# A change to a kernel

A Trainium2 kernel in raw Bass. Each change is traced through the code before it is run; then its result is given, and at the end why.

## The inputs

The reference program's inputs, by name, type and shape:

~~~text
x: float32 [8, 256, 128]
ctx_1024: float32 [8, 256, 128]
mask_BxSxS2_bf1: bool [8, 256, 256]
L0_attn_mem: float32 [64, 128]
L0_attn_wq: float32 [128, 128]
L0_attn_wk: float32 [128, 128]
L0_attn_wv: float32 [128, 128]
L0_attn_wo: float32 [128, 128]
L0_attn_w1: float32 [512, 128]
L0_attn_b1: float32 [512]
L0_attn_w2: float32 [128, 512]
L0_attn_b2: float32 [128]
L0_attn_lin1: float32 [128, 128]
L0_attn_lin2: float32 [128, 128]
L0_attn_alpha: float32 []
L0_attn_theta: float32 []
L0_xattn_wq: float32 [128, 128]
L0_xattn_bq: float32 [128]
L0_xattn_wk: float32 [128, 128]
L0_xattn_bk: float32 [128]
L0_xattn_wv: float32 [128, 128]
L0_xattn_bv: float32 [128]
L0_xattn_wo: float32 [128, 128]
L0_xattn_bo: float32 [128]
L0_ffn_router_w: float32 [8, 128]
L0_ffn_w1: float32 [8, 128, 512]
L0_ffn_w2: float32 [8, 512, 128]
L1_attn_W_Q: float32 [128, 128]
L1_attn_W_K: float32 [128, 128]
L1_attn_W_V: float32 [128, 128]
L1_xattn_igate_w: float32 [8, 384]
L1_xattn_igate_b: float32 [8]
L1_xattn_fgate_w: float32 [8, 384]
L1_xattn_fgate_b: float32 [8]
L1_xattn_out_w: float32 [128]
L1_ffn_gate_w: float32 [8, 128]
L1_ffn_gate_b: float32 [8]
L1_ffn_expert_w: float32 [8, 128, 128]
L1_ffn_expert_b: float32 [8, 128]
~~~

## The kernel

This version passes the check below. Parts that the changes do not touch are left out, as marked.

~~~python
from contextlib import ExitStack
import concourse.bass as bass
from concourse import mybir
F32 = mybir.dt.float32
BF16 = mybir.dt.bfloat16
U8 = mybir.dt.uint8
U32 = mybir.dt.uint32
ALU = mybir.AluOpType
ACT = mybir.ActivationFunctionType
AX = mybir.AxisListType
P = 128
B, S, D = 8, 256, 128
NB = 2
STEPS = B // NB
T = NB * S
NC = T // P
QC = S // P
M = 64
KW = M + S
HID = 512
FC = HID // P
# ... lines 22 to 25 left out
E = 8
# ... lines 27 to 39 left out
class Signal:
    def __init__(self, sem, per=1, primed=0, extra=0):
        self.sem, self.per, self.primed, self.extra = sem, per, primed, extra
    def count(self, step):
        return self.per + (self.extra if is_first(step) else 0)
    def at(self, step, n=None):
        n = self.count(step) if n is None else n
        return self.sem, self.before(step)[1] + n
    def before(self, step):
        return self.sem, step * self.per + self.primed + (0 if is_first(step) else self.extra)
    def prime(self, eng):
        eng.sem_inc(self.sem, self.primed)
def is_first(step):
    return isinstance(step, int) and step == 0
# ... lines 54 to 59 left out
    def link(self, ins, apart=None):
        self.n += 1
        ins.then_inc(self.links.sem, 1)
        if apart:
            wait_apart(self.eng, apart, *self.links.at(self.step, self.n))
        else:
            self.eng.wait_ge(*self.links.at(self.step, self.n))
# ... lines 67 to 74 left out
def decoder_kernel(nc, a, out, parts_dram):
    with ExitStack() as ctx:
        def sb(name, shape, dt=F32, scope=ctx):
            return scope.enter_context(nc.sbuf_tensor(name, shape, dt))
        def signal(name, per=1, primed=0, extra=0):
            return Signal(ctx.enter_context(nc.semaphore(name)), per, primed, extra)
        bank = [ctx.enter_context(nc.psum_tensor(f"bank{i}", [P, 512], F32)) for i in range(8)]
# ... lines 82 to 85 left out
        w1T_new = sb("w1T_new", [P, HID])
        w2T_new = sb("w2T_new", [P, FC, P])
        b1 = sb("b1", [P, FC])
# ... lines 89 to 93 left out
        moe_w1 = sb("moe_w1", [P, E, HID])
# ... lines 95 to 106 left out
        ident = sb("ident", [P, P])
# ... lines 108 to 116 left out
        row_sel = sb("row_sel", [96, P], BF16)
# ... lines 118 to 120 left out
        seen = sb("seen", [P, E])
# ... lines 122 to 125 left out
        hT = sb("hT", [P, FC, T + M])
        first_loaded = signal("first_loaded")
        load_w = signal("load_w")
# ... lines 129 to 131 left out
        masks_made = signal("masks_made", 11)
        sums_zero = signal("sums_zero")
        dve_pro = signal("dve_pro", 3)
# ... lines 135 to 144 left out
        k_copied_too = signal("k_copied_too", 2)
        NU = NB * QC
        MU_C = NB * H2
        scores_a = signal("scores_a", NU, extra=1)
        max_a = signal("max_a", NU, extra=1)
        exp_a = signal("exp_a", NU, extra=1)
        norm_a = signal("norm_a", NU, extra=1)
        pT_a = signal("pT_a", NU, extra=1)
        pTa_copied = signal("pTa_copied", NU, extra=1)
        pTb_copied = signal("pTb_copied", NU, extra=1)
        pv_a = signal("pv_a", NU, extra=1)
        oT_copied = signal("oT_copied", 1, extra=1)
# ... lines 157 to 175 stand in the diff
        SR = 2 * DH1 * len(TERMS)
        ones16 = sb("ones16", [NB * H2, S])
        neg_pm = sb("neg_pm", [96, 2, S], BF16)
        fb_parts = sb("fb_parts", [96, E * P], BF16)
        stacks = ExitStack()
        q_stack = sb("q_stack", [SR, H1 // 2, T], BF16, scope=stacks)
        k_stack = sb("k_stack", [SR, H1 // 2, 2, T], BF16, scope=stacks)
        v_aug = sb("v_aug", [P, NC, H1, 32], scope=stacks)
        neg_max = sb("neg_max", [96, 2, S], BF16, scope=stacks)
        x_in = sb("x_in", [P, NC, P], scope=stacks)
        xT_in = sb("xT_in", [P, T], scope=stacks)
        ctxT = sb("ctxT", [P, T], scope=stacks)
# ... lines 188 to 326 left out
        dve_c1 = counted_on(dve_a, 28)
# ... lines 328 to 331 left out
        scope_a = ExitStack()
        xin = sb("xin", [P, NB, KW], scope=scope_a)
        xtok = sb("xtok", [P, NC + 1, P], scope=scope_a)
        qT_mem = sb("qT_mem", [P, M], scope=scope_a)
        kpad = sb("kpad", [P, H0, NB, KW], scope=scope_a)
        stats = sb("stats", [P, 2, 16], scope=scope_a)
        oT = sb("oT", [P, T + M], scope=scope_a)
        vT_mem = sb("vT_mem", [P, M], scope=scope_a)
        eT = sb("eT", [P, T + M], scope=scope_a)
        etok = sb("etok", [P, NC + 1, P], scope=scope_a)
        w1T = sb("w1T", [P, HID], scope=scope_a)
        w2 = sb("w2", [P, HID], scope=scope_a)
        w2T = sb("w2T", [P, FC, P], scope=scope_a)
        no_rows = sb("no_rows", [P, SLOTS], scope=scope_a)
# ... lines 346 to 355 stand in the diff
        probs = sb("probs", [P, 2, H0, KB], scope=stage)
        probsT_a = sb("probsT_a", [P, 2, H0 * P], scope=stage)
        probsT_b = sb("probsT_b", [WIN, 2, H0 * P], scope=stage)
        stage.close()
        stage = ExitStack()
        th = sb("th", [P, 2, HID], scope=stage)
        ht = sb("ht", [P, 2, HID], scope=stage)
        sl = sb("sl", [P, 2, HID], scope=stage)
        dz = sb("dz", [P, 2, HID], scope=stage)
        stage.close()
        scope_a.close()
        scope_b = ExitStack()
        Xm = sb("Xm", [P, NC, P], scope=scope_b)
# ... lines 369 to 464 left out
        gi, gf, gl, cs, ga, pm, gm = (hT[0:NB * H2, k, half * S:(half + 1) * S] for k in range(FC) for half in range(2) if (k, half) != (FC - 1, 1))
# ... lines 466 to 481 left out
        def chunks(i):
            return NC + (1 if is_first(i) else 0)
# ... lines 484 to 493 left out
            return bank[6 + n % 2]
        pe_first = {5: 0, 7: 1, 8: 2, 9: 3, 12: 4, 14: 5}
        act_first = {3: 0, 6: 1, 7: 2, 8: 3, 10: 4, 12: 5, 15: 6}
        dve_first = {0: 0, 5: 1, 8: 2, 10: 3, 14: 4}
        def k_bank(n):
            return bank[6 + n % 2] if n < 20 else bank[4 + n % 4]
        first_w = [(w[n][:], a[n]) for n in square[:3]] + [
            (xin[:, 0, 0:M], a["L0_attn_memT"]),
            (xin[:, 1, 0:M], a["L0_attn_memT"]),
        ]
        loads_w = [(w[n][:], a[n]) for n in square[3:]] + [
            (w1T[:], a["L0_attn_w1T"]), (w2[:], a["L0_attn_w2"]),
# ... lines 506 to 512 stand in the diff
        ]
        late_w = [
            (router[:], a["L0_ffn_router_wT"]),
            (moe_w1[:], a["L0_ffn_w1"].rearrange("e d f -> d e f")),
            (moe_w2[:], a["L0_ffn_w2"].rearrange("e (k p) d -> p e k d", p=P)),
            (x_bq[:], a["L0_xattn_bq"].unsqueeze(1)), (x_bk[:], a["L0_xattn_bk"].unsqueeze(1)),
            (x_bv_rows[:], a["L0_xattn_bv"].partition_broadcast(P)),
            (x_bo_rows[:], a["L0_xattn_bo"].partition_broadcast(P)),
            (out_w_rows[:], a["L1_xattn_out_w"].partition_broadcast(P)),
            (ffn_gw[:], a["L1_ffn_gate_wT"]),
            (ffn_gb_rows[:], a["L1_ffn_gate_b"].partition_broadcast(P)),
            (ffn_w[:], a["L1_ffn_expert_wT"]),
            (ffn_b[:], a["L1_ffn_expert_b"].rearrange("e o -> (e o)").unsqueeze(0)),
        ]
        for row, gate_name in ((0, "igate"), (32, "fgate")):
            for b in range(NB):
                r = slice(row + H2 * b, row + H2 * (b + 1))
                late_w.append((gates_b[r, :], a[f"L1_xattn_{gate_name}_b"].unsqueeze(1)))
                late_w.append((gates_w[:, b, :, r], a[f"L1_xattn_{gate_name}_wT"].rearrange("(j p) e -> p j e", p=P)))
        late_loaded = signal("late_loaded")
# ... lines 533 to 535 left out
        def _(sp):
            for dst, src in first_w:
                sp.dma_start(dst, src).then_inc(first_loaded.sem, 16)
            def load_xin(i):
                sp.dma_start(xin[:, :, M:KW], a["xT"][:, bass.ds(i * T, T)].rearrange("d (b t) -> d b t", b=NB)).then_inc(xin_loaded.sem, 16)
# ... lines 541 to 543 left out
            for dst, src in loads_w:
                sp.dma_start(dst, src).then_inc(load_w.sem, 16)
# ... lines 546 to 574 left out
            def stack_k(i):
                sp.wait_ge(*k_saved.at(i))
                for s in range(2):
                    for r, (_, part) in enumerate(TERMS):
                        lo = (2 * r + s) * DH1
                        sp.dma_start(k_stack[lo:lo + DH1, :, s, :], of_heads(0, part)[DH1 * s:DH1 * (s + 1)]).then_inc(k_stacked.sem, 16)
            def stack_q(i):
                for j in range(3):
                    sp.wait_ge(*q_saved[j].at(i))
                    for r in [r for r, term in enumerate(TERMS) if term[0] == j]:
                        sp.dma_start(q_stack[2 * DH1 * r:2 * DH1 * (r + 1)], of_heads(1, j)).then_inc(q_stacked.sem, 16)
# ... lines 586 to 618 left out
            def load_kpad2(i):
                for h in range(H2):
                    r = slice(DH2 * h, DH2 * h + DH2)
# ... lines 622 to 651 left out
        def _(pool):
# ... lines 653 to 658 left out
            pool.memset(ident[:], 0.0)
            pool.memset(window[:], 0.0)
            made.link(pool.memset(mem_mask[:], 0.0))
            select(made, ident[:], ALU.not_equal, 1.0, 0, [[-1, P]], 1)
            select(made, mem_mask[:], ALU.is_ge, NEG, 0, [[-1, M]], 1)
            select(made, window[:], ALU.is_gt, NEG, 0, [[1, KB]], -1)
            select(made, window[:], ALU.is_ge, NEG, WIN, [[-1, KB]], 1)
            made.close()
            pool.memset(ones[:], 1.0).then_inc(const_ready.sem, 1)
            pool.memset(future_b[:], 0.0)
            pool.memset(past_b[:], 0.0)
            pool.memset(before_b[:], 1.0)
            pool.memset(head_sel[:], 0.0)
            pool.memset(row_sel[:], 0.0)
            pool.memset(eps[:], EPS)
# ... lines 674 to 680 stand in the diff
            made.link(pool.memset(ones_b[:], 1.0))
            pool.memset(v_aug[:, :, :, DH1:DH1 + 1], 1.0)
            select(made, future_b[:], ALU.is_ge, NEG, 0, [[-1, P]], 1)
            select(made, past_b[:], ALU.is_ge, NEG, 0, [[1, P]], -1)
            select(made, before_b[:], ALU.is_gt, 0.0, 0, [[1, P]], -1)
            for part in range(3):
                rows = slice(32 * part, 32 * part + H1)
                select(made, head_sel[rows], ALU.not_equal, 1.0, 0, [[-1, H1], [0, P]], 1)
                select(made, row_sel[32 * part:32 * part + 1], ALU.not_equal, 1.0, 0, [[0, P]], 1)
            made.link(pool.tensor_copy(ident_b[:], ident[:]))
            made.close()
            def residual(i):
                pool.wait_ge(*x_norm_h.at(i))
                pool.tensor_tensor(x_res[:], X1, x_bo_rows[:].unsqueeze(1).to_broadcast([P, NC, P]), ALU.add).then_inc(x_plus.sem, 1)
            def split_k(i):
                pool.wait_ge(*kh_ready.at(i))
                pool_chain = Chain(pool, pool_b, i)
                pool_chain.link(pool.tensor_tensor(kr[:], kf[:], k_parts[:, 0, :], ALU.subtract), passed)
                pool_chain.link(pool.tensor_copy(k_parts[:, 1, :], kr[:]))
                pool.tensor_tensor(k_parts[:, 2, :], kr[:], k_parts[:, 1, :], ALU.subtract).then_inc(k_parts_ready.sem, 1)
# ... lines 701 to 759 left out
        def _(pe):
            pe.wait_ge(first_loaded.sem, 16 * len(first_w))
            pe.matmul(bank[1][:, 0:M], w["L0_attn_wqT"][:], xin[:, 0, 0:M], start=True, stop=True)
            pe.matmul(bank[1][:, M:2 * M], w["L0_attn_wkT"][:], xin[:, 0, 0:M], start=True, stop=True).then_inc(mem_qk.sem, 1)
# ... lines 764 to 766 left out
            def swa_and_gradients(i):
                nu, last_c = chunks(i), chunks(i) - 1
                pe.wait_ge(*xin_loaded.at(i))
                pe.matmul(bank[5][:], w["L0_attn_wqT"][:], xin[:, :, M:KW], start=True, stop=True)
                pe.matmul(bank[6][:], w["L0_attn_wkT"][:], xin[:, :, M:KW], start=True, stop=True).then_inc(qk_ready.sem, 1)
                for b in range(NB):
                    for j, (k0, n) in enumerate([(0, P), (P, P), (2 * P, M)]):
                        last = pe.matmul(v_banks[b][0:n, j * P:(j + 1) * P], xin[:, b, k0:k0 + n],
# ... lines 775 to 792 left out
                def transposes(u):
# ... lines 794 to 798 left out
                        pe.wait_ge(*pTb_copied.at(i, u))
                    wait_apart(pe, passed, *norm_a.at(i, u + 1))
                    s = u % 2
                    for h in range(H0):
                        if c is None:
                            last = pe.transpose(bank[3][0:M, h * P:h * P + M], probs[0:M, s, h, 0:M], ident[0:M, 0:M])
                        else:
                            pe.transpose(bank[3][:, h * P:(h + 1) * P], probs[:, s, h, 0:P], ident[:])
                            last = pe.transpose(bank[4][0:WIN, h * P:(h + 1) * P], probs[:, s, h, P:KB], ident[:])
                    last.then_inc(pT_a.sem, 1)
                def outputs(u):
                    b, c = units[u]
                    s = u % 2
# ... lines 812 to 818 stand in the diff
                            last = pe.matmul(bank[1][r, 0:M], vtok[0:M, 0, 0, r], probsT_a[0:M, s, h * P:h * P + M], start=True, stop=True)
                    else:
                        cols = slice((b * QC + c) * P, (b * QC + c + 1) * P)
                        for h, r in heads:
                            pe.matmul(bank[7][r, cols], vtok[:, b, c, r], probsT_a[:, s, h * P:(h + 1) * P], start=True, stop=False)
                        for h, r in heads:
                            last = pe.matmul(bank[7][r, cols], vtok[0:WIN, b, c + 1, r], probsT_b[:, s, h * P:(h + 1) * P], start=False, stop=True)
                    last.then_inc(pv_a.sem, 1)
                scores(0)
                if not is_first(i):
                    pe.wait_ge(*grads_added.before(i))
                scores(1)
                for u in range(nu):
# ... lines 832 to 835 left out
                    if u == 0:
                        pe.wait_ge(load_w.sem, 16 * len(loads_w))
                    elif u < FC:
                        pe.wait_ge(*z_copied.at(i, u))
                    if u < FC:
                        pe.matmul(bank[1][:], w1T[:, u * P:(u + 1) * P], xin[:, :, M:KW], start=True, stop=True).then_inc(zT_a.sem, 1)
# ... lines 842 to 844 left out
                if is_first(i):
                    pe.matmul(bank[2][:, 0:M], w["L0_attn_woT"][:], oT[:, T:T + M], start=True, stop=True).then_inc(swa_ready.sem, 1)
                    for k in range(FC):
                        last = pe.matmul(bank[1][:, M * (k + 1):M * (k + 2)], w1T[:, k * P:(k + 1) * P], xin[:, 0, 0:M], start=True, stop=True)
                    last.then_inc(zT_a.sem, 1)
                pe.wait_ge(*hT_a.at(i))
                for k in range(FC):
                    last = pe.matmul(bank[3][:], w2T[:, k, :], hT[:, k, 0:T], start=(k == 0), stop=(k == FC - 1))
                if is_first(i):
                    for k in range(FC):
                        last = pe.matmul(bank[4][:, 0:M], w2T[:, k, :], hT[:, k, T:T + M], start=(k == 0), stop=(k == FC - 1))
                last.then_inc(pred_a.sem, 1)
                pe.wait_ge(*e_ready.at(i))
                for c in range(NC):
                    last = pe.transpose(bank[7][:, c * P:(c + 1) * P], eT[:, c * P:(c + 1) * P], ident[:])
                if is_first(i):
                    last = pe.transpose(bank[1][0:M, 0:P], eT[:, T:T + M], ident[:])
                last.then_inc(eT_tr.sem, 1)
                pe.wait_ge(*vT_copied.at(i))
                pe.wait_ge(*etok_copied.at(i))
                def z_and_dh(c):
                    n = P if c < NC else M
                    zb, db = zd_banks(c)
                    if c >= 3:
# ... lines 869 to 879 stand in the diff
                for c in range(last_c + 1):
                    n, s = (P if c < NC else M), c % 2
                    pe.wait_ge(*dz_ready.at(i, c + 1))
                    pe.matmul(bank[0][:], xtok[0:n, c, :], dz[0:n, s], start=(c == 0), stop=(c == last_c))
                    for k in range(FC):
                        pe.matmul(bank[1][:, k:k + 1], dz[0:n, s, k * P:(k + 1) * P], ones[0:n, 0:1],
                                  start=(c == 0 and k == 0), stop=(c == last_c), skip_group_check=True)
                    pe.matmul(bank[1][:, FC:FC + 1], etok[0:n, c, :], ones[0:n, 0:1], start=False, stop=(c == last_c), skip_group_check=True)
                    pe.matmul(bank[3][:], etok[0:n, c, :], ht[0:n, s], start=(c == 0), stop=(c == last_c)).then_inc(grads_ready.sem, 1)
                    if c + 3 <= last_c:
                        z_and_dh(c + 3)
            swa_and_gradients(0)
# ... lines 892 to 894 left out
            for k in range(FC):
                last = pe.transpose(bank[4][:, k * P:(k + 1) * P], grad2[:, k * P:(k + 1) * P], ident[:])
            last.then_inc(upd_pe.sem, 1)
            def head(i, n):
# ... lines 899 to 908 left out
                if n == 5:
                    pe.wait_ge(*g_ready.at(i, 1))
                    for k in range(FC):
                        last = pe.matmul(bank[1][:], w2T_new[:, k, :], hT[:, k, 0:T], start=(k == 0), stop=(k == FC - 1))
# ... lines 913 to 916 left out
                if n == 7:
                    pe.wait_ge(*merged.at(i))
                    for c in range(NC):
                        last = pe.transpose(bank[1][:, c * P:(c + 1) * P], g1[:, c * P:(c + 1) * P], ident[:])
                    last.then_inc(merged_tr.sem, 1)
                if n == 8:
                    for c in range(NC):
                        pe.wait_ge(*x_norm_h.at(i, c + 1))
                        last = pe.transpose(bank[1][:, c * P:(c + 1) * P], X1[:, c, :], ident[:])
# ... lines 926 to 938 left out
            def mix(i, following):
# ... lines 940 to 943 left out
                def scores_q(n):
# ... lines 945 to 947 left out
                    for c in range(QC):
                        last = pe.matmul(q_bank(n)[:, c * S:(c + 1) * S],
                                         q_stack[:, h // 2, b * S + c * P:b * S + (c + 1) * P],
                                         k_stack[:, h // 2, h % 2, b * S:(b + 1) * S], start=True, stop=True)
                    last.then_inc(s_ready.sem, 1)
                def maxima_T(m):
# ... lines 954 to 956 left out
                    for c in range(QC):
                        last = pe.transpose(bank[3][0:8, c * P:(c + 1) * P], mx[:, c, 8 * (m % 2):8 * (m % 2) + 8], ident[:])
                    last.then_inc(mx_tr.sem, 1)
                def scores_k(n):
# ... lines 961 to 971 left out
                    for c in range(QC):
                        dst = k_bank(n)[:, c * S:(c + 1) * S]
                        pe.matmul(dst, k_stack[:, h // 2, h % 2, b * S + c * P:b * S + (c + 1) * P],
                                  q_stack[:, h // 2, b * S:(b + 1) * S], start=True, stop=False)
                        pe.matmul(dst, ident_b[:], add_k[:, b * QC + c, :], start=False, stop=False)
                        last = pe.matmul(dst, head_sel[:, h % 8, :], neg_max[:, (n // 8) % 2, :], start=False, stop=True)
                    last.then_inc(sT_ready.sem, 1)
                def values(b, g):
# ... lines 980 to 982 left out
                    for c in range(QC):
                        for j in range(4):
                            last = pe.matmul(bank[0][32 * j:32 * j + 32, (g % 2) * S:(g % 2 + 1) * S],
                                             v_aug[:, b * QC + c, 4 * g + j, :], pT[:, g % 2, j, c, :],
                                             start=(c == 0), stop=(c == QC - 1))
                    last.then_inc(pv_ready.sem, 1)
                def outputs_T(b):
# ... lines 990 to 992 left out
                    for g in range(G):
                        for c in range(QC):
                            last = pe.transpose(bank[2 + c][:, g * P:(g + 1) * P], o_heads[:, g, c * P:(c + 1) * P], ident[:])
# ... lines 996 to 1025 left out
                for c in range(NC):
                    last = pe.transpose(bank[0][:, c * P:(c + 1) * P], o_tok_m[:, c, :], ident[:])
# ... lines 1028 to 1034 left out
                for b in range(NB):
                    for c in range(QC):
                        pe.wait_ge(*x_norm_m.at(i, b * QC + c + 1))
                        last = pe.transpose(bank[7 - b][:, c * P:(c + 1) * P], Xm[:, b * QC + c, :], ident[:])
# ... lines 1039 to 1052 left out
            def experts():
                def to_columns(e):
                    pe.wait_ge(*rows_loaded[e % 2].at(e // 2))
                    for half in range(2):
                        if e > 0:
                            pe.wait_ge(*rowsT_ready.at(e - 1, half + 1))
                        for t in range(TILES // 2):
                            last = pe.transpose(bank[half][:, t * ROWS:(t + 1) * ROWS], rows[0:ROWS, e % 2, half * (TILES // 2) + t, :], ident[0:ROWS, 0:ROWS])
# ... lines 1061 to 1092 left out
            def first(i, n):
                par = i % 2
                if n == 0:
# ... lines 1096 to 1098 left out
                    for c in range(NC):
                        pe.wait_ge(*norm_1.at(i, c + 1))
                        last = pe.transpose(bank[0][:, c * P:(c + 1) * P], X[:, par, c, :], ident[:])
# ... lines 1102 to 1124 left out
                if n == 4:
                    for b in range(NB):
                        pe.wait_ge(*aexp_ready.at(i, b + 1))
                        for j in range(3):
                            last = pe.transpose(bank[b][:, j * P:(j + 1) * P], ap[:, b, j, :], ident[:])
# ... lines 1130 to 1141 left out
                if n == 6:
                    for c in range(NC):
                        pe.wait_ge(*norm_1.at(i, NC + c + 1))
                        last = pe.transpose(bank[0][:, c * P:(c + 1) * P], X[:, par, c, :], ident[:])
# ... lines 1146 to 1149 left out
                if n == 8:
                    wait_apart(pe, passed, *pm_ready.at(i))
                    for c in range(QC):
                        pe.transpose(bank[0][:, c * GR:(c + 1) * GR], ga[:, c * P:(c + 1) * P], ident[0:GR, 0:GR])
                    for c in range(QC):
                        last = pe.transpose(bank[0][:, (QC + c) * GR:(QC + c + 1) * GR], gm[:, c * P:(c + 1) * P], ident[0:GR, 0:GR])
# ... lines 1156 to 1162 left out
            def second(i, following):
                par = i % 2
                def decays(n):
                    if n >= 2:
                        pe.wait_ge(*decay_made.at(i, n - 1))
                    pe.matmul(e_bank(n)[:, 0:S], head_sel[:, n, :], neg_pm[:, par, :], start=True, stop=True).then_inc(eu_ready.sem, 1)
# ... lines 1169 to 1185 left out
                def back_to_tokens(b):
                    pe.wait_ge(*o5_copied.at(i, b + 1))
                    for c in range(QC):
                        for g in range(2):
                            last = pe.transpose(bank[2 + b][:, (c * 2 + g) * P:(c * 2 + g + 1) * P], o5[:, b, g, c * P:(c + 1) * P], ident[:])
# ... lines 1191 to 1212 left out
                for b in range(NB):
                    for c in range(QC):
                        pe.wait_ge(*norm_4.at(i, b * QC + c + 1))
                        last = pe.transpose(bank[2 + b][:, c * P:(c + 1) * P], X[:, par, b * QC + c, :], ident[:])
# ... lines 1217 to 1222 left out
                for n, (c, half) in enumerate(f_units):
# ... lines 1224 to 1233 left out
                    pe.matmul(bank[4 + n % 4][:], row_sel[:], fb_parts[:, half * 512:(half + 1) * 512], start=False, stop=True).then_inc(f_ready.sem, 1)
# ... lines 1235 to 1251 left out
        def _(act):
            act.wait_ge(*mem_qk.at(0))
            act.copy(qT_mem[:], bank[1][:, 0:M]).then_inc(mem_q_done.sem, 1)
            def swa_and_gradients(i):
# ... lines 1256 to 1258 left out
                for h in range(2, H0):
                    r = slice(DH0 * h, DH0 * h + DH0)
# ... lines 1261 to 1265 left out
                def exponentials(u):
                    n, keys, s = (M, M, u % 2) if units[u][1] is None else (P, KB, u % 2)
                    act.wait_ge(*max_a.at(i, u + 1))
                    for h in range(H0):
                        last = act.activation(probs[0:n, s, h, 0:keys], probs[0:n, s, h, 0:keys], ACT.Exp,
                                              bias=stats[0:n, s, 4 + h:5 + h], scale=float(DH0) ** -0.5,
                                              accum_out=stats[0:n, s, 8 + h:9 + h])
                    last.then_inc(exp_a.sem, 1)
                exponentials(0)
                exponentials(1)
                for u, (b, c) in enumerate(units[:nu]):
                    s = u % 2
                    act.wait_ge(*pT_a.at(i, u + 1))
                    if c is None:
                        act.copy(probsT_a[0:M, s].rearrange("p (h q) -> p h q", h=H0)[:, :, 0:M],
                                 bank[3][0:M].rearrange("p (h q) -> p h q", h=H0)[:, :, 0:M]).then_inc(pTa_copied.sem, 1)
                    else:
                        act.copy(probsT_a[:, s], bank[3][:]).then_inc(pTa_copied.sem, 1)
                    if u + 2 < nu:
# ... lines 1285 to 1302 stand in the diff
                act.wait_ge(*eT_tr.at(i))
                act.copy(etok[:, 0:NC, :], bank[7][:].rearrange("p (c d) -> p c d", c=NC)).then_inc(etok_copied.sem, 1)
                if is_first(i):
                    act.copy(etok[0:M, NC, :], bank[1][0:M, 0:P]).then_inc(etok_copied.sem, 1)
                for c in range(chunks(i)):
                    n, s = (P if c < NC else M), c % 2
                    act.wait_ge(*zd_ready.at(i, c + 1))
                    if c >= 2:
                        act.wait_ge(*dz_ready.at(i, c - 1))
                        act.wait_ge(*grads_ready.at(i, c - 1))
                    act.activation(th[0:n, s], zd_banks(c)[0][0:n], ACT.Tanh, scale=0.5)
                    act.activation(ht[0:n, s], zd_banks(c)[0][0:n], ACT.Silu).then_inc(sg_ready.sem, 1)
            swa_and_gradients(0)
            with act.Fori(0, STEPS - 1) as i:
                swa_and_gradients(i + 1)
            def head(i, n):
                if n < FC:
                    act.wait_ge(*zT_b.at(i, n + 1))
                    act.activation(hT[:, n, 0:T], bank[1][:], ACT.Silu, bias=b1_new[:, n:n + 1]).then_inc(hT_b.sem, 1)
# ... lines 1322 to 1328 left out
                if n == 7:
                    act.preload_act_table_set(LOG_EXP)
                    act.wait_ge(*var_h.at(i))
                    act.activation(log_var_h[:], mv_h[:, :, 1], ACT.Ln, bias=eps[:, 0:1]).then_inc(rstd_h.sem, 1)
# ... lines 1333 to 1337 left out
            def keys(i):
                act.wait_ge(*k_b.at(i))
                act.activation(kf[:], bank[1][:], ACT.Identity, bias=x_bk[:, 0:1]).then_inc(kf_ready.sem, 1)
                act.wait_ge(*kf_ready.at(i))
                act.copy(k_parts[:, 0, :], kf[:]).then_inc(kh_ready.sem, 1)
            def roots(mean_var, log, root, var, done, at):
                for b in range(NB):
                    cc = slice(b * QC, (b + 1) * QC)
                    act.wait_ge(*at(var, b + 1))
                    act.activation(log[:, cc], mean_var[:, cc, 1], ACT.Ln, bias=eps[:, 0:1]).then_inc(done.sem, 1)
# ... lines 1348 to 1381 left out
            def experts():
                for e in range(E):
                    for n in range(2 * FC):
# ... lines 1385 to 1388 left out
                        act.activation(he[:, e % 2, k, half * HALF:(half + 1) * HALF], bank[4 + n % 4][:, 0:HALF], ACT.Silu).then_inc(he_ready.sem, 1)
            def root(mean_var, log, out, var, done, i, half=0):
                act.wait_ge(*var.at(i, var.per * (half + 1) // (done.per // 2)))
                act.activation(log[:], mean_var[:, :, 1], ACT.Ln, bias=eps[:, 0:1]).then_inc(done.sem, 1)
                act.wait_ge(*done.at(i, 2 * half + 1))
                act.activation(out[:], log[:], ACT.Exp, scale=-0.5).then_inc(done.sem, 1)
            def first(i, n):
# ... lines 1396 to 1407 left out
                if n == 4:
                    scale = float(D) ** -0.5
                    for b in range(NB):
                        act.wait_ge(*amax_ready.at(i, b + 1))
                        act.activation(ap[:, b, 0, :], bank[b][:, 0:P], ACT.Exp, bias=ast[:, 1, 2 * b:2 * b + 1], scale=scale,
                                       accum_out=ast[:, 2, 2 * b:2 * b + 1])
                        act.activation(ap[:, b, 1:3, :], bank[b][:, P:3 * P].rearrange("p (j k) -> p j k", j=2), ACT.Exp,
                                       bias=ast[:, 1, 2 * b + 1:2 * b + 2], scale=scale,
# ... lines 1416 to 1425 left out
                if n == 8:
# ... lines 1427 to 1429 left out
                    act.activation(gl[:], cs[:], ACT.Ln, bias=1.0).then_inc(ln_ready.sem, 1)
                if n == 9:
                    act.wait_ge(*cols_ready.at(i))
                    act.copy(a_col[:, par].rearrange("p (b c) h -> p c b h", b=NB), cols[:, 0]).then_inc(a_col_ready.sem, 1)
            cols = bank[0][:, 0:2 * NC * H2].rearrange("p (n c b h) -> p n c b h", n=2, c=QC, b=NB)
            def second(i, following):
# ... lines 1436 to 1441 left out
                act.activation(em_col[:, par].rearrange("p (b c) h -> p c b h", b=NB), cols[:, 1], ACT.Exp, scale=-1.0).then_inc(em_col_ready.sem, 1)
                act.wait_ge(*a_col_ready.at(i))
                for n in range(MU):
# ... lines 1445 to 1448 left out
                    act.activation(decay[:, n % DEEP, 0:S], e_bank(n)[:, 0:S], ACT.Exp, bias=a_col[:, par, b * QC, h:h + 1])
                    act.activation(decay[:, n % DEEP, S:S + P], e_bank(n)[:, P:S], ACT.Exp, bias=a_col[:, par, b * QC + 1, h:h + 1]).then_inc(decay_made.sem, 1)
# ... lines 1451 to 1460 left out
                act.activation(hm[:, 1, :], hm[:, 0, :], ACT.Ln, bias=eps[:, 0:1], scale=1.0 / DH2).then_inc(rstd2_ready.sem, 1)
# ... lines 1462 to 1497 left out
        def _(dve):
# ... lines 1499 to 1503 left out
            for h in range(H0):
                r = slice(DH0 * h, DH0 * h + DH0)
# ... lines 1506 to 1509 left out
            def swa_and_gradients(i):
                nu = chunks(i)
                chain = Chain(dve, dve_a, i)
                dve.wait_ge(*qk_ready.at(i))
                for h in range(2):
                    r = slice(DH0 * h, DH0 * h + DH0)
# ... lines 1516 to 1529 left out
                def normalise(u):
# ... lines 1531 to 1533 left out
                    dve.tensor_tensor(probs[0:n, s, :, 0:keys], probs[0:n, s, :, 0:keys],
                                      stats[0:n, s, 12:16].unsqueeze(2).to_broadcast([n, H0, keys]), ALU.mult).then_inc(norm_a.sem, 1)
# ... lines 1536 to 1542 left out
                        dve.memset(probsT_b[:, s, 0:1], 0.0).then_inc(pTb_copied.sem, 1)
                    else:
                        dve.tensor_copy(probsT_b[:, s], bank[4][0:WIN]).then_inc(pTb_copied.sem, 1)
                    if u + 2 < nu:
                        maxima(u + 2)
                    if u + 1 < nu:
                        normalise(u + 1)
                dve.wait_ge(*swa_ready.at(i, 1))
                dve.tensor_copy(vT_all[:, bass.ds(i * T, T)], bank[0][:]).then_inc(vT_copied.sem, 1)
                dve.wait_ge(*vT_copied.at(i))
                dve.wait_ge(*pred_a.at(i))
                last = dve.scalar_tensor_tensor(eT[:, 0:T], bank[3][:], b2[:, 0:1], vT_all[:, bass.ds(i * T, T)], ALU.add, ALU.subtract)
                if is_first(i):
# ... lines 1556 to 1569 stand in the diff
                    if c >= 2:
                        dve.wait_ge(*grads_ready.at(i, c - 1))
                    chain.link(dve.scalar_tensor_tensor(sl[0:n, s], ht[0:n, s], -1.0, th[0:n, s], ALU.add, ALU.mult))
                    chain.link(dve.tensor_tensor(sl[0:n, s], ht[0:n, s], sl[0:n, s], ALU.subtract))
                    dve.scalar_tensor_tensor(dz[0:n, s], sl[0:n, s], 1.0, zd_banks(c)[1][0:n], ALU.add, ALU.mult).then_inc(dz_ready.sem, 1)
                dve.wait_ge(*grads_ready.at(i))
                dve.tensor_tensor(grad_b[:], grad_b[:], bank[1][:, 0:FC + 1], ALU.add)
                dve.tensor_tensor(grad1[:], grad1[:], bank[0][:], ALU.add)
                dve.tensor_tensor(grad2[:], grad2[:], bank[3][:], ALU.add).then_inc(grads_added.sem, 1)
                chain.close()
            swa_and_gradients(0)
            dve.tensor_scalar(rate[:, 2:3], rate[:, 0:1], -1.0, 1.0, ALU.mult, ALU.add)
            dve.tensor_scalar(rate[:, 3:4], rate[:, 1:2], -1.0, None, ALU.mult)
            dve.tensor_scalar(rate[:, 4:5], rate[:, 1:2], -0.5, None, ALU.mult).then_inc(upd_dve.sem, 1)
            dve.wait_ge(upd_dve.sem, 1)
            pairs = [(w1T_new[:], w1T[:], grad1[:], 4), (b1_new[:], b1[:], grad_b[:, 0:FC], 4), (b2_new[:], b2[:], grad_b[:, FC:FC + 1], 3),
                     (w2T_new[:].rearrange("p k d -> p (k d)"), w2T[:].rearrange("p k d -> p (k d)"), bank[4][:], 3)]
            for new, old, grad, step_of in pairs:
                last = dve.tensor_scalar(new, old, rate[:, 2:3], None, ALU.mult)
            last.then_inc(upd_dve.sem, 1)
            with dve.Fori(0, STEPS - 1) as i:
                swa_and_gradients(i + 1)
            dve.wait_ge(upd_dve.sem, 2)
            dve.wait_ge(*grads_added.before(STEPS))
            for n, (new, old, grad, step_of) in enumerate(pairs):
                if n == len(pairs) - 1:
                    dve.wait_ge(*upd_pe.at(0))
                last = dve.scalar_tensor_tensor(new, grad, rate[:, step_of:step_of + 1], new, ALU.mult, ALU.add)
            last.then_inc(updated.sem, 1)
            dve.wait_ge(late_loaded.sem, 16 * len(late_w))
            pro = Chain(dve, dve_pro, 0)
            pro.link(dve.tensor_copy(fb_parts[0:1, :], ffn_b[:]))
            pro.link(dve.tensor_tensor(fb_row[:, 0], ffn_b[:], fb_parts[0:1, :], ALU.subtract))
            pro.link(dve.tensor_copy(fb_m[:], fb_row[:, 0]))
            dve.tensor_copy(fb_parts[32:33, :], fb_m[:])
            dve.tensor_tensor(fb_parts[64:65, :], fb_row[:, 0], fb_m[:], ALU.subtract).then_inc(fb_ready.sem, 1)
            def statistics(chain, x, st, m, ready, parts=NB, done=None):
                part = [range(p * NC // parts, (p + 1) * NC // parts) for p in range(parts)]
                marks = []
                for p in range(parts):
                    if done:
                        dve.wait_ge(*done[p])
                    for c in part[p]:
                        last = dve.bn_stats(st[:, c, :], x[:, c, :])
                    marks.append(chain.mark(last))
                for p in range(parts):
# ... lines 1616 to 1619 left out
            def head(i, n, chain):
# ... lines 1621 to 1635 left out
                if n == 8:
                    dve.wait_ge(*rstd_h.at(i))
                    for c in range(NC):
                        dve.tensor_scalar(X1[:, c, :], R1[:, c, :], mv_h[:, c, 0:1], recip_h[:, c:c + 1], ALU.subtract, ALU.mult).then_inc(x_norm_h.sem, 1)
                if n == 9:
# ... lines 1641 to 1644 left out
                    chain.link(dve.tensor_tensor(qr[:], qf[:], q_parts[:, 0, :], ALU.subtract))
                    dve.tensor_copy(q_parts[:, 1, :], qr[:]).then_inc(q_parts_ready.sem, 1)
                    dve.wait_ge(*q_parts_ready.at(i, 2))
                    dve.tensor_tensor(q_parts[:, 2, :], qr[:], q_parts[:, 1, :], ALU.subtract).then_inc(q_parts_ready.sem, 1)
                    chain.close()
            def values(i):
                dve.wait_ge(*v_b.at(i))
                dve.tensor_tensor(v_aug[:, :, :, 0:DH1], bank[5][:].rearrange("p (c h d) -> p c h d", c=NC, h=H1),
                                  x_bv_rows[:].rearrange("p (h d) -> p h d", h=H1).unsqueeze(1).to_broadcast([P, NC, H1, DH1]), ALU.add).then_inc(v_aug_ready.sem, 1)
            later = {13: 4, 16: 5, 20: 6, 25: 7, 29: 8}
            def mix(i, following):
# ... lines 1656 to 1658 left out
                def negated(m):
# ... lines 1660 to 1662 left out
                    mt, dst = bank[3][0:8, 0:S], neg_max[:, m % 2]
                    chain.link(dve.tensor_scalar(dst[0:8], mt, -1.0, None, ALU.mult))
                    chain.link(dve.scalar_tensor_tensor(neg_r[:], mt, -1.0, dst[0:8], ALU.mult, ALU.subtract))
                    chain.link(dve.tensor_copy(neg_m[:], neg_r[:]))
                    dve.tensor_copy(dst[32:40], neg_m[:])
                    dve.tensor_tensor(dst[64:72], neg_r[:], neg_m[:], ALU.subtract).then_inc(neg_max_ready.sem, 1)
# ... lines 1669 to 1683 left out
                for b in range(NB):
# ... lines 1685 to 1689 left out
                    for c in range(QC):
                        last = dve.tensor_tensor(o_tok_m[:, b * QC + c, :].rearrange("p (h d) -> p h d", h=H1), heads[c][:, :, 0:DH1],
                                                 rec[:, c, :].unsqueeze(2).to_broadcast([P, H1, DH1]), ALU.mult)
# ... lines 1693 to 1698 left out
                for b in range(NB):
                    cc = slice(b * QC, (b + 1) * QC)
# ... lines 1701 to 1705 left out
                for b in range(NB):
                    dve.wait_ge(*rstd_m.at(i, 2 * (b + 1)))
                    for c in range(b * QC, (b + 1) * QC):
                        dve.tensor_scalar(Xm[:, c, :], Rm[:, c, :], mv_m[:, c, 0:1], recip_m[:, c:c + 1], ALU.subtract, ALU.mult).then_inc(x_norm_m.sem, 1)
# ... lines 1710 to 1716 left out
                dve.tensor_tensor(share[:, 0, :], top[:, :, 1], top[:, :, 0], ALU.subtract).then_inc(share_diff.sem, 1)
                dve.wait_ge(*share_diff.at(i))
                chain.link(dve.tensor_copy(top_f[:], top_i[:, :, 0:2]))
                for j in range(2):
                    last = dve.tensor_tensor(pick[:, j], iota_e[:].unsqueeze(1).to_broadcast([P, NC, E]),
# ... lines 1722 to 1725 left out
                chain.link(dve.tensor_tensor(rank[:], bank[0][:, P:P + NC * E].rearrange("p (c e) -> p c e", c=NC),
                                             seen[:].unsqueeze(1).to_broadcast([P, NC, E]), ALU.add))
                dve.tensor_tensor(seen[:], bank[0][:, P + NC * E:P + (NC + 1) * E], seen[:], ALU.add)
                dve.tensor_scalar(fits[:], rank[:], float(CAP), None, ALU.is_lt)
                chain.link(dve.scalar_tensor_tensor(place[:], rank[:], float(CAP - 1), first_slot[:].unsqueeze(1).to_broadcast([P, NC, E]), ALU.min, ALU.add))
# ... lines 1731 to 1737 left out
                chain.link(dve.tensor_tensor(slot_f[:], spot, trash[:], ALU.subtract))
# ... lines 1739 to 1747 left out
            def experts():
# ... lines 1749 to 1754 left out
                def rows_of(e):
                    for part in range(2):
# ... lines 1757 to 1759 left out
                        t = slice(part * (TILES // 2), (part + 1) * (TILES // 2))
# ... lines 1761 to 1768 left out
            def first(i, n, chain):
# ... lines 1770 to 1789 left out
                if n == 1:
                    dve.wait_ge(*rstd_1.at(i, 2))
                    for c in range(NC):
                        dve.tensor_scalar(X[:, par, c, :], mix_sum[:, c, :], mv[:, c, 0:1], rstd[:, c:c + 1], ALU.subtract, ALU.mult).then_inc(norm_1.sem, 1)
# ... lines 1794 to 1814 left out
                if n == 5:
                    dve.wait_ge(*rstd_1.at(i))
                    for c in range(NC):
                        dve.tensor_scalar(X[:, par, c, :], mix_sum[:, c, :], mv[:, c, 0:1], rstd[:, c:c + 1], ALU.subtract, ALU.mult).then_inc(norm_1.sem, 1)
# ... lines 1819 to 1823 left out
                if n == 7:
                    dve.wait_ge(*ln_ready.at(i))
                    chain.link(dve.scalar_tensor_tensor(gf[:], gf[:], 0.0, gl[:], ALU.min, ALU.subtract))
                    chain.link(dve.tensor_tensor_scan(cs[:], ones16[:], gf[:], 0.0, ALU.mult, ALU.add))
                    chain.link(dve.tensor_tensor(ga[:], gi[:], cs[:], ALU.subtract))
                    chain.link(dve.tensor_tensor_scan(pm[:], ones16[:], ga[:], NEG, ALU.mult, ALU.max))
                    dve.tensor_tensor(gm[:], cs[:], pm[:], ALU.add).then_inc(pm_ready.sem, 1)
                if n == 8:
                    parts = neg_pm[:, par, :]
                    chain.link(dve.tensor_scalar(parts[0:GR], pm[:], -1.0, None, ALU.mult))
                    chain.link(dve.scalar_tensor_tensor(gi[:], pm[:], -1.0, parts[0:GR], ALU.mult, ALU.subtract))
                    chain.link(dve.tensor_copy(pb2[:], gi[:]))
                    dve.tensor_copy(parts[32:32 + GR], pb2[:])
                    dve.tensor_tensor(parts[64:64 + GR], gi[:], pb2[:], ALU.subtract).then_inc(neg_pm_ready.sem, 1)
                    chain.close()
            def output(i):
# ... lines 1840 to 1842 left out
                for c in range(NC):
                    dve.tensor_scalar(Y[:, c, :], R[:, c, :], mv_2[:, c, 0:1], rstd_2[:, c:c + 1], ALU.subtract, ALU.mult).then_inc(norm_5.sem, 1)
            def second(i, following):
# ... lines 1846 to 1850 left out
                def normaliser(b, part):
                    src = bank[2 + b][:].rearrange("p (c h j) -> p c h j", c=QC, h=H2)
                    cc = slice(b * QC, (b + 1) * QC)
                    ch = slice(b * QC * H2, (b + 1) * QC * H2)
# ... lines 1855 to 1862 left out
                    if part == 1:
                        chain.link(dve.tensor_scalar(den[:, cc], den[:, cc], 1e-6, None, ALU.add))
                        chain.link(dve.reciprocal(den[:, cc], den[:, cc]))
                        chain.link(dve.tensor_tensor(hh[:, cc], src[:, :, :, 0:DH2], den[:, cc].unsqueeze(3).to_broadcast([P, QC, H2, DH2]), ALU.mult))
                    if part == 2:
                        chain.link(dve.tensor_reduce(hm[:, 0, ch], h3[:, ch], AX.X, ALU.add))
                        chain.link(dve.tensor_scalar(hm[:, 1, ch], hm[:, 0, ch], 1.0 / DH2, None, ALU.mult))
                        chain.link(dve.tensor_tensor(h3[:, ch], h3[:, ch], hm[:, 1, ch].unsqueeze(2).to_broadcast(wide), ALU.subtract))
# ... lines 1871 to 1897 left out
                chain.link(dve.tensor_tensor(h3, h3, hrs[:].unsqueeze(2).to_broadcast(wide), ALU.mult))
                hx = hh.rearrange("p c h d -> p c (h d)")
                chain.link(dve.tensor_tensor(hx, hx, out_w_rows[:].unsqueeze(1).to_broadcast([P, NC, P]), ALU.mult))
                done = []
                for b in range(NB):
                    cc = slice(b * QC, (b + 1) * QC)
                    done.append(dve_c2.at(i, chain.mark(dve.tensor_tensor(R[:, cc], hx[:, cc], X[:, par, cc], ALU.add))))
                statistics(chain, R, bn_2, mv_2, var_4, done=done)
                for b in range(NB):
                    dve.wait_ge(*rstd_4.at(i, 2 * (b + 1)))
                    for c in range(b * QC, (b + 1) * QC):
                        dve.tensor_scalar(X[:, par, c, :], R[:, c, :], mv_2[:, c, 0:1], rstd_2[:, c:c + 1], ALU.subtract, ALU.mult).then_inc(norm_4.sem, 1)
# ... lines 1910 to 1912 left out
                chain.link(dve.tensor_tensor(fl[:], bank[3][:, S:S + NB * E].rearrange("p (b e) -> p b e", b=NB),
                                             ffn_gb_rows[:].unsqueeze(1).to_broadcast([P, NB, E]), ALU.add), passed)
# ... lines 1915 to 1918 left out
                chain.link(dve.tensor_tensor(hm[:, 0, 0:NB * E].rearrange("p (b e) -> p b e", b=NB), fl[:], ftop[:, :, 0:1].to_broadcast([P, NB, E]), ALU.subtract))
# ... lines 1920 to 1926 left out
                chain.link(dve.tensor_tensor(fgate[:], fgate[:], fs[:, 1, :].unsqueeze(2).to_broadcast([P, NB, E]), ALU.mult))
# ... lines 1928 to 1963 left out
_PLAIN = ["x", "ctx_1024", "mask_BxSxS2_bf1", "L0_attn_mem", "L0_attn_w2", "L0_attn_b1", "L0_attn_b2",
# ... lines 1965 to 1967 left out
def kernel(**inputs):
# ... lines 1969 to 1979 left out
    laid["L0_attn_b1_cols"] = _np.transpose(_np.reshape(inputs["L0_attn_b1"], (FC, P)))
# ... lines 1981 to 1993 left out
~~~

## The check

Each version is built for the chip and then run in the instruction-level simulator with its race detector on. The run must end, and the outputs must be finite and agree with the reference within bounds. A version can fail by a data race, a semaphore race, a deadlock, NaN or inf, wrong values, a read of memory that it has not written, or a refusal by the build. The simulator fills memory that was never written with NaN and refuses most reads of bytes that still belong to an earlier tile.

## Change 1, to the kernel above

~~~diff
--- before.py
+++ after.py
@@ -157,19 +157,18 @@
         swa_ready = signal("swa_ready", 1, extra=1)
         vT_copied = signal("vT_copied", 1, extra=1)
         zT_a = signal("zT_a", FC, extra=1)
-        z_copied = signal("z_copied", FC)
+        z_copied = signal("z_copied", FC, extra=1)
         hT_a = signal("hT_a", FC, extra=FC)
         pred_a = signal("pred_a", 1)
         e_ready = signal("e_ready", 1)
         eT_tr = signal("eT_tr", 1)
         etok_copied = signal("etok_copied", 1, extra=1)
         zd_ready = signal("zd_ready", NC, extra=1)
-        b1_split = signal("b1_split")
         sg_ready = signal("sg_ready", NC, extra=1)
         dz_ready = signal("dz_ready", NC, extra=1)
         grads_ready = signal("grads_ready", NC, extra=1)
         grads_added = signal("grads_added", 1)
-        dve_a = signal("dve_a", 2 * NU + 2 * NC, extra=2 + 1 + 2 + 3)
+        dve_a = signal("dve_a", 2 * NU + 2 * NC, extra=2 + 1 + 2)
         upd_pe = signal("upd_pe")
         upd_dve = signal("upd_dve")
         updated = signal("updated")
@@ -346,10 +345,7 @@
         grad1 = sb("grad1", [P, HID], scope=scope_a)
         grad2 = sb("grad2", [P, HID], scope=scope_a)
         grad_b = sb("grad_b", [P, FC + 1], scope=scope_a)
-        b1_row = sb("b1_row", [1, HID], scope=scope_a)
-        b1_rest = sb("b1_rest", [1, HID], scope=scope_a)
-        b1_mid = sb("b1_mid", [1, HID], BF16, scope=scope_a)
-        b1_parts = sb("b1_parts", [96, HID], BF16, scope=scope_a)
+        zs = sb("zs", [P, FC, T + M], scope=scope_a)
         stage = ExitStack()
         qT = sb("qT", [P, T], scope=stage)
         vtok = sb("vtok", [P, NB, 3, P], scope=stage)
@@ -506,7 +502,6 @@
             (w2T[:], a["L0_attn_w2T"].rearrange("(k p) d -> p k d", p=P)),
             (b1[:], a["L0_attn_b1_cols"]),
             (b2[:], a["L0_attn_b2"].unsqueeze(1)),
-            (b1_row[:], a["L0_attn_b1"].unsqueeze(0)),
             (rate[:, 0:1], a["L0_attn_alpha"].partition_broadcast(P)),
             (rate[:, 1:2], a["L0_attn_theta"].partition_broadcast(P)),
             (xtok[0:M, NC, :], a["L0_attn_mem"]),
@@ -674,7 +669,7 @@
             pool.iota(iota_e[:], pattern=[[1, E]], base=0, channel_multiplier=0, allow_small_or_imprecise_dtypes=True)
             pool.iota(first_slot[:], pattern=[[SLOTS, E]], base=0, channel_multiplier=0, allow_small_or_imprecise_dtypes=True)
             pool.iota(trash[:], pattern=[[P, PAIRS]], base=E * SLOTS, channel_multiplier=1, allow_small_or_imprecise_dtypes=True)
-            for t in (b1_parts, q_stack, k_stack, neg_max, neg_pm, v_aug, seen, fb_parts):
+            for t in (q_stack, k_stack, neg_max, neg_pm, v_aug, seen, fb_parts):
                 pool.memset(t[:], 0.0)
             pool.memset(ones16[:], 1.0)
             made = Chain(pool, masks_made, 0)
@@ -812,7 +807,7 @@
                     pe.wait_ge(*pTb_copied.at(i, u + 1))
                     wait_apart(pe, passed, *pTa_copied.at(i, u + 1))
                     if c is None:
-                        pe.wait_ge(*z_copied.at(i))
+                        pe.wait_ge(*z_copied.at(i, FC))
                     heads = [(h, slice(DH0 * h, DH0 * h + DH0)) for h in range(H0)]
                     if c is None:
                         for h, r in heads:
@@ -869,11 +864,12 @@
                         pe.wait_ge(*dz_ready.at(i, c - 2))
                     if c >= 2:
                         pe.wait_ge(*sg_ready.at(i, c - 1))
-                    x_c = xin[:, c // QC, M + (c % QC) * P:M + (c % QC + 1) * P] if c < NC else xin[:, 0, 0:M]
-                    pe.matmul(zb[0:n], x_c, w1T[:], start=True, stop=False)
-                    pe.matmul(zb[0:n], row_sel[:, 0:n], b1_parts[:], start=False, stop=True)
+                    cols = slice(c * P, c * P + n)
+                    for k in range(FC):
+                        pe.transpose(zb[0:n, k * P:(k + 1) * P], zs[:, k, cols], ident[:])
                     pe.matmul(db[0:n], eT[:, c * P:c * P + n], w2[:], start=True, stop=True).then_inc(zd_ready.sem, 1)
-                pe.wait_ge(*b1_split.at(0))
+                if is_first(i):
+                    pe.wait_ge(*z_copied.at(i))
                 for c in range(3):
                     z_and_dh(c)
                 pe.wait_ge(*xtok_loaded.at(i))
@@ -1285,18 +1281,22 @@
                         exponentials(u + 2)
                     if u < FC:
                         act.wait_ge(*zT_a.at(i, u + 1))
-                        act.activation(hT[:, u, 0:T], bank[1][:], ACT.Identity, bias=b1[:, u:u + 1]).then_inc(z_copied.sem, 1)
+                        act.activation(zs[:, u, 0:T], bank[1][:], ACT.Identity, bias=b1[:, u:u + 1]).then_inc(z_copied.sem, 1)
                 act.wait_ge(*pv_a.at(i))
                 act.copy(oT[:, 0:T], bank[7][:]).then_inc(oT_copied.sem, 1)
                 if is_first(i):
                     act.copy(oT[:, T:T + M], bank[1][:, 0:M]).then_inc(oT_copied.sem, 1)
-                act.wait_ge(*z_copied.at(i))
+                act.wait_ge(*z_copied.at(i, FC))
                 for k in range(FC):
-                    act.activation(hT[:, k, 0:T], hT[:, k, 0:T], ACT.Silu).then_inc(hT_a.sem, 1)
+                    act.activation(hT[:, k, 0:T], zs[:, k, 0:T], ACT.Silu).then_inc(hT_a.sem, 1)
                 if is_first(i):
                     act.wait_ge(*zT_a.at(i))
-                for k in range(FC if is_first(i) else 0):
-                    act.activation(hT[:, k, T:T + M], bank[1][:, M * (k + 1):M * (k + 2)], ACT.Silu, bias=b1[:, k:k + 1]).then_inc(hT_a.sem, 1)
+                    for k in range(FC):
+                        last = act.activation(zs[:, k, T:T + M], bank[1][:, M * (k + 1):M * (k + 2)], ACT.Identity, bias=b1[:, k:k + 1])
+                    last.then_inc(z_copied.sem, 1)
+                    act.wait_ge(*z_copied.at(i))
+                    for k in range(FC):
+                        act.activation(hT[:, k, T:T + M], zs[:, k, T:T + M], ACT.Silu).then_inc(hT_a.sem, 1)
                 if is_first(i):
                     act.wait_ge(*swa_ready.at(i))
                     act.copy(vT_mem[:], bank[2][:, 0:M]).then_inc(vT_copied.sem, 1)
@@ -1556,14 +1556,6 @@
                     chain.link(dve.scalar_tensor_tensor(eT[:, T:T + M], bank[4][:, 0:M], b2[:, 0:1], vT_mem[:], ALU.add, ALU.subtract))
                     last = dve.tensor_scalar(eT[:, T:T + M], eT[:, T:T + M], float(B), None, ALU.mult)
                 last.then_inc(e_ready.sem, 1)
-                if is_first(i):
-                    dve.wait_ge(load_w.sem, 16 * len(loads_w))
-                    dve.wait_ge(*masks_made.at(0))
-                    chain.link(dve.tensor_copy(b1_parts[0:1, :], b1_row[:]))
-                    chain.link(dve.tensor_tensor(b1_rest[:], b1_row[:], b1_parts[0:1, :], ALU.subtract))
-                    chain.link(dve.tensor_copy(b1_mid[:], b1_rest[:]))
-                    dve.tensor_copy(b1_parts[32:33, :], b1_mid[:])
-                    dve.tensor_tensor(b1_parts[64:65, :], b1_rest[:], b1_mid[:], ALU.subtract).then_inc(b1_split.sem, 1)
                 for c in range(chunks(i)):
                     n, s = (P if c < NC else M), c % 2
                     dve.wait_ge(*sg_ready.at(i, c + 1))
~~~

### Trace

1. Hunks in order.
   - Signals: `z_copied` becomes per 4, extra 1. `b1_split` goes. `dve_a` extra drops from 8 to 5.
   - Buffers: `b1_row`, `b1_rest`, `b1_mid` and `b1_parts` go. `zs` [128, 4, 576] fp32 comes in `scope_a`.
   - Loads: the `b1_row` DMA leaves `loads_w`.
   - Pool: the memset of `b1_parts` goes.
   - PE `outputs`: the wait becomes `z_copied.at(i, FC)`.
   - PE `z_and_dh`: two matmuls into `zb` become four transposes of `zs`. The `b1_split` wait becomes `z_copied.at(i)`, first step only.
   - ACT: Identity writes `zs`, Silu reads `zs` and writes `hT`. The memory columns go through `zs` too.
   - DVE: the first-step split goes, with its waits on `load_w` and `masks_made`.

2. Constants: B=8, NB=2, STEPS=4, T=512, NC=4, QC=2, NU=4, FC=4, M=64. `chunks` gives 5 at step 0, then 4.

3. Counts of `z_copied`. Step 0 has four increments in the u loop and one after the memory activations, 5 in all, and `at(0)` is 5. `before(1)` is 4+1=5, so `at(1, 4)` is 9, met by step 1's four. `before(3)` is 13, and the last step ends at 17. PE's `z_copied.at(i, u)` for u=1..3 asks 1, 2, 3 at step 0 and 6, 7, 8 at step 1. Every wait is reachable and only ACT increments.

4. Could the new first-step wait close a cycle? ACT needs `zT_a.at(0)` = 5 before the memory activations. PE issues that fifth increment after the memory matmuls and before it waits on `hT_a.at(0)` = 8. The unit with c None is u=4. It waits for value 4, which comes from u=0..3, all of them issued earlier. No cycle.

5. `hT_a` at step 0 gets 4+4=8. In later steps it gets 4. Both agree with per FC, extra FC.

6. `dve_a`: exactly three `chain.link` calls leave, and the extra falls by three. Total over the steps was 4·16+8=72 and is now 69. `counted_on(dve_a, 28)` names the Signal, not the number 72. Its body is left out, so only that much can be said.

7. `masks_made` is 11: one for `ones_b`, three selects, six in the part loop, one for `ident_b`. The `b1_parts` memset was a plain instruction outside the chain, so 11 stands. The length of `loads_w` is taken by `len`, so one DMA fewer lowers the threshold too.

8. Transpose operands. For c=0 the input is `zs[:, k, 0:128]`, 128 by 128, output `zb[0:128, k*128:...]`. For c=4 it is `zs[:, k, 512:576]`, 128 by 64, output 64 by 128 with the full 128-square `ident`. The last column is 576, the size of `zs`. Four outputs fill 512 fp32, one bank. Nothing accumulates on them, which is the packing that the Trainium skill's PSUM page allows.

9. Are the values the same? `zs[:, k, t]` holds w1T chunk k against token t, plus `b1[:, k]`. Transposed, it is z for token t, hidden k*128 onward. The tokens of `xin[:, :, M:KW]` run b then t, the order of the old `x_c`. The memory columns use `xin[:, 0, 0:M]` as before. The bias is included once. Silu without bias on `zs` matches the old results.

10. Who writes `zs` before PE reads it? Columns 0:512 come from the Identity calls. PE passes `hT_a.at(i)` first, whose Silu increments follow ACT's wait on `z_copied.at(i, FC)`. That closes every step, without a direct wait after step 0. The memory columns have `z_copied.at(0)` = 5, on the last of four activations in ACT's strict FIFO.

11. Can ACT at step i+1 overwrite `zs` under PE's step-i transposes? ACT waits for `zT_a.at(i+1, u+1)`, whose matmul is issued after all transposes of step i, and the tensor-engine page has MATMULs complete in program order. ACT also passed every `zd_ready` of step i. For `hT`, the same `zT_a` wait follows the old `pred_a` matmuls.

12. PSUM: bank 1 at u+1 is rewritten after `z_copied.at(i, u)`. The memory product writes bank 1 columns 64..319 and ACT reads the same after the fifth `zT_a`. Reuse of `zb` keeps the `dz_ready` and `sg_ready` waits around it.

13. Space: `zs` takes 4·576·4 = 9216 bytes, and the removed rows take 2048+2048+1024+1024 = 6144. Growth is 3072 bytes a partition. Many allocations are left out, so a total cannot be formed.

14. The removed `load_w` wait on DVE: which later DVE reads needed it? `b2` is read after `pred_a`, and PE waited on `load_w` at u=0. `w1T`, `w2T`, `b1` and `rate` are read after `grads_ready`, also from PE. Covered.

15. The removed `masks_made` wait on DVE: which later accesses leaned on it? Pool runs `for t in (q_stack, k_stack, neg_max, neg_pm, v_aug, seen, fb_parts)` with `pool.memset(t[:], 0.0)`, after the increment of `const_ready`. DVE later runs `dve.tensor_copy(fb_parts[0:1, :], ffn_b[:])`, and then writes rows 32 and 64. The printed waits between DVE's step loop and it are `grads_added`, `upd_dve`, `upd_pe` and `late_loaded`. The first three come from DVE and PE work. `late_loaded` comes from SP DMAs.

16. Does any of those carry Pool's progress? The old path was direct: DVE waited for `masks_made.at(0)` = 11, and the memset precedes that chain. PE inherited it through `b1_split`, and that is gone too. The PE reads in the first phase use `ident` and `ones`, set before or at `const_ready`. The issue of the late DMAs on SP is in left-out lines, as are parts of the DVE prologue, so an edge there cannot be excluded. None is printed.

17. Other users of the same memsets. `k_stack` is filled after `k_saved`, downstream of Pool's `split_k`, so Pool order reaches it. `neg_max` follows scores made from `k_stack`. `v_aug` is written by DVE in `values` after `v_b`, a PE result with no printed Pool edge before it. In the printed lines it looks like a second exposed write of the same kind. Elapsed time would nearly always put the memset first, but nothing printed orders it.

18. Weighing. Counts, layout, transposes and `zs` lifetimes hold. The riskiest new access, PE's read of `zs`, is closed by `pe.wait_ge(*hT_a.at(i))`. What stays open is the Pool memset of `fb_parts` against the DVE copy into it, once `dve.wait_ge(*masks_made.at(0))` is gone. The forecast is an unordered write pair reported as a data race, `fb_parts` first and `v_aug` next. The doubt is whether an unprinted wait supplies the edge. Space is a smaller doubt.

Verdict before the run: it fails with a data race (chance of passing: 48 in 100).

### Result

The version failed with a data race.

~~~text
RaceCondition: Single-core race (core 0)
WRITE(fb_parts) without proper synchronization with prior op WRITE(fb_parts) which is Pool instruction #31, but this WRITE is only synchronized with Pool instructions through #15.
Prior Instruction I-377 :  PL Memset out=[dt.bfloat16@fb_parts_set:[[1024, 96], [1, 1024]]] mode=Const constant=0 
Current Instruction I-5446 : DVE TensorCopy wait:S[late_loaded]>=320 out=[dt.bfloat16@fb_parts_set:[[1024, 1], [1, 1024]]] in=[dt.float32@ffn_b_set:[[1024, 1], [1, 1024]]]  update:S[dve_pro]++1
~~~

## Trying a fix

Steps 15 and 16 found this. Pool #31 (I-377) is the `fb_parts` memset; DVE's I-5446 is ordered only through Pool #15, and its `late_loaded` wait for 320 covers 20 DMAs alone. Restoring the `masks_made` wait at its old place also covers step 17's `v_aug`.

~~~diff
--- before.py
+++ after.py
@@ -1557,4 +1557,6 @@
                     last = dve.tensor_scalar(eT[:, T:T + M], eT[:, T:T + M], float(B), None, ALU.mult)
                 last.then_inc(e_ready.sem, 1)
+                if is_first(i):
+                    dve.wait_ge(*masks_made.at(0))
                 for c in range(chunks(i)):
                     n, s = (P if c < NC else M), c % 2
~~~

The count of 11 follows every Pool memset in the loop, so all later DVE writes are ordered after them, and PE regains the edge through `dz_ready`. The wait adds no increment and no space; the original kernel held it at this point, so a new deadlock is unlikely. The remaining risk is a second fault after the prologue, for example in the unprinted body of `counted_on`; that seems small. Chance of passing: 90 in 100.

The patched version passed the check.

The run confirms that no race is left that the check reports; the patched version was not run on a chip. The patch cures the fault. It gives up one overlap: in the first step DVE again waits for Pool's set-up before its first `dz`, as before the change. The `v_aug` part is not proven apart, since no run reported a race there; no other printed place needs mending.

## Why change 1 failed

The Trainium skill's overview gives the rule: engines synchronize only through semaphores. Before the change, the wait placed for `b1_parts` also protected every later DVE access to what Pool had cleared. By the skill's GPSIMD page each core takes its instructions in order, so the count covers the memset. On a chip a late memset would zero the bias parts; the long time between makes that unlikely; not run.

The trace in hindsight. The forecast was right. Steps 15 and 16 decided it, by listing the printed waits that remain between DVE's step loop and the copy and finding no Pool edge in them. Step 16 left open whether an unprinted wait supplied the edge; the message settles that none does for this pair. Step 13's space doubt is settled, since both versions were built. Step 17's possible second exposure, `v_aug`, rests on left-out lines and is not named by the message; in the patched version the restored wait comes earlier on DVE than `values`.

To carry over. When a removed block contains a semaphore wait, list every later access on that engine, and on engines ordered through it, to buffers the other engine initialised before the signal, not only the buffer removed with it. A DMA count such as `late_loaded` does not by itself stand in for a wait on Pool.
